# Score and centring handshake split per PSUM bank, with the start-up order of the Activation and Vector queues rearranged

A Trainium2 kernel in raw Bass, reviewed for correctness before it was run.

## The reference

~~~python
import numpy as np
import jax
import jax.numpy as jnp
def _softmax(x, axis=-1):
    return jax.nn.softmax(x, axis=axis)
def _gelu(x):
    return jax.nn.gelu(x, approximate=True)
def _silu(x):
    return jax.nn.silu(x)
def _sigmoid(x):
    return jax.nn.sigmoid(x)
def _layernorm(x, axis=-1, eps=1e-05):
    m = jnp.mean(x, axis=axis, keepdims=True)
    v = jnp.var(x, axis=axis, keepdims=True)
    return (x - m) / jnp.sqrt(v + eps)
def _scatter_add(tgt, idx, src, axis=0):
    return tgt.at[idx].add(src)
def _segment_sum(src, seg, n):
    return jax.ops.segment_sum(src, seg, n)
kernel_name = 'mk_flamingo_gated_d1_seqx_r4_1e13eb'
def setup_inputs(seed: int=0):
    np.random.seed(seed)
    _w = jnp.asarray
    def _rec_inputs():
        import jax
        import jax.numpy as jnp
        _rk = jax.random.key(seed)
        x = -0.0002928 + 1 * jax.random.normal(jax.random.fold_in(_rk, 1), (2, 1024, 256), jnp.float32)
        _lenS = 1024 - jax.random.randint(jax.random.fold_in(_rk, 7), (2,), 0, max(1, 1024 // 4) + 1, jnp.int32)
        _lenS2 = 77 - jax.random.randint(jax.random.fold_in(_rk, 8), (2,), 0, max(1, 77 // 4) + 1, jnp.int32)
        _ctx_1024P = jax.random.normal(jax.random.fold_in(_rk, 11), (2, 16, 256), jnp.float32)
        _ctx_1024c = jax.random.dirichlet(jax.random.fold_in(_rk, 511), 0.3 * jnp.ones((16,), jnp.float32), (2, 77))
        _ctx_1024t = jnp.einsum('bsk,bkd->bsd', _ctx_1024c, _ctx_1024P)
        _ctx_1024t = _ctx_1024t * jax.lax.rsqrt(jnp.mean(jnp.square(_ctx_1024t)) + 1e-12) * 0.953939
        ctx_1024 = -1.52775e-05 + 0.999936 * (_ctx_1024t + 0.3 * jax.random.normal(jax.random.fold_in(_rk, 611), (2, 77, 256), jnp.float32))
        _g = jax.random.normal(jax.random.fold_in(_rk, 9001), (2, 1), jnp.float32)
        _g = jnp.sign(_g) * jnp.maximum(jnp.abs(_g), 1.0) + (_g == 0) * 1.0
        g_xattn = _g[0]
        g_ffn = _g[1]
        return (x, ctx_1024, g_xattn, g_ffn)
    x, ctx_1024, g_xattn, g_ffn = _rec_inputs()
    def _L0_xattn_setup():
        import jax, jax.numpy as jnp
        import numpy as np
        DIM = 256
        NUM_HEADS = 8
        HEAD_DIM = 64
        INNER = NUM_HEADS * HEAD_DIM
        key = jax.random.key(seed)
        ks = jax.random.split(key, 7)
        B, N, M = (8, 128, 1024)
        x = jax.random.normal(ks[0], (B, N, DIM), dtype=jnp.float32)
        context = jax.random.normal(ks[1], (B, M, DIM), dtype=jnp.float32)
        s_in = 1.0 / np.sqrt(DIM)
        s_inner = 1.0 / np.sqrt(INNER)
        Wq = jax.random.normal(ks[2], (DIM, INNER), dtype=jnp.float32) * s_in
        Wk = jax.random.normal(ks[3], (DIM, INNER), dtype=jnp.float32) * s_in
        Wv = jax.random.normal(ks[4], (DIM, INNER), dtype=jnp.float32) * s_in
        Wo = jax.random.normal(ks[5], (INNER, DIM), dtype=jnp.float32) * s_inner
        bo = jax.random.normal(ks[6], (DIM,), dtype=jnp.float32) * 0.01
        return {'x': x, 'context': context, 'Wq': Wq, 'Wk': Wk, 'Wv': Wv, 'Wo': Wo, 'bo': bo}
    _L0_xattn_all = _L0_xattn_setup()
    _L0_xattn_in = {k: v for k, v in _L0_xattn_all.items() if k in ('Wq', 'Wk', 'Wv', 'Wo', 'bo')}
    del _L0_xattn_all
    def _L0_ffn_setup():
        import jax, jax.numpy as jnp
        import numpy as np
        def fixed_quant(x, width, frac_width):
            scale = jnp.float32(2.0 ** frac_width)
            imax = jnp.float32(2 ** (width - 1) - 1)
            imin = jnp.float32(-2 ** (width - 1))
            return jnp.clip(jnp.round(x * scale), imin, imax) / scale
        IN_F, HID_F, OUT_F = (256, 1024, 256)
        B, S = (4, 512)
        ACT_Q = (8, 4)
        W_Q = (8, 6)
        BIAS_Q = (8, 6)
        def quantized_linear(x, w, b):
            xq = fixed_quant(x, *ACT_Q)
            wq = fixed_quant(w, *W_Q)
            bq = fixed_quant(b, *BIAS_Q)
            return jnp.einsum('bsi,oi->bso', xq, wq) + bq
        def quantized_relu(x):
            return jax.nn.relu(fixed_quant(x, *ACT_Q))
        key = jax.random.key(seed)
        k_x, k_w1, k_b1, k_w2, k_b2 = jax.random.split(key, 5)
        x = jax.random.normal(k_x, (B, S, IN_F), dtype=jnp.float32)
        w1 = jax.random.normal(k_w1, (HID_F, IN_F), dtype=jnp.float32) / np.sqrt(IN_F)
        b1 = jax.random.normal(k_b1, (HID_F,), dtype=jnp.float32) / np.sqrt(IN_F)
        w2 = jax.random.normal(k_w2, (OUT_F, HID_F), dtype=jnp.float32) / np.sqrt(HID_F)
        b2 = jax.random.normal(k_b2, (OUT_F,), dtype=jnp.float32) / np.sqrt(HID_F)
        return {'x': x, 'w1': w1, 'b1': b1, 'w2': w2, 'b2': b2}
    _L0_ffn_all = _L0_ffn_setup()
    _L0_ffn_in = {k: v for k, v in _L0_ffn_all.items() if k in ('w1', 'b1', 'w2', 'b2')}
    del _L0_ffn_all
    return {'x': x, 'ctx_1024': ctx_1024, 'g_xattn': g_xattn, 'g_ffn': g_ffn, 'L0_xattn_Wq': _L0_xattn_in['Wq'], 'L0_xattn_Wk': _L0_xattn_in['Wk'], 'L0_xattn_Wv': _L0_xattn_in['Wv'], 'L0_xattn_Wo': _L0_xattn_in['Wo'], 'L0_xattn_bo': _L0_xattn_in['bo'], 'L0_ffn_w1': _L0_ffn_in['w1'], 'L0_ffn_b1': _L0_ffn_in['b1'], 'L0_ffn_w2': _L0_ffn_in['w2'], 'L0_ffn_b2': _L0_ffn_in['b2']}
def reference(x, ctx_1024, g_xattn, g_ffn, L0_xattn_Wq, L0_xattn_Wk, L0_xattn_Wv, L0_xattn_Wo, L0_xattn_bo, L0_ffn_w1, L0_ffn_b1, L0_ffn_w2, L0_ffn_b2):
    import jax
    import jax.numpy as jnp
    def _L0_xattn_ref(x, context, Wq, Wk, Wv, Wo, bo):
        import jax, jax.numpy as jnp
        import numpy as np
        DIM = 256
        NUM_HEADS = 8
        HEAD_DIM = 64
        INNER = NUM_HEADS * HEAD_DIM
        B, N, _ = x.shape
        M = context.shape[1]
        scale = HEAD_DIM ** (-0.5)
        q = (x @ Wq).reshape(B, N, NUM_HEADS, HEAD_DIM).transpose(0, 2, 1, 3)
        k = (context @ Wk).reshape(B, M, NUM_HEADS, HEAD_DIM).transpose(0, 2, 1, 3)
        v = (context @ Wv).reshape(B, M, NUM_HEADS, HEAD_DIM).transpose(0, 2, 1, 3)
        attn = jax.nn.softmax(jnp.einsum('bhnd,bhmd->bhnm', q, k) * scale, axis=-1)
        out = jnp.einsum('bhnm,bhmd->bhnd', attn, v)
        out = out.transpose(0, 2, 1, 3).reshape(B, N, INNER)
        return out @ Wo + bo
    def _L0_ffn_ref(x, w1, b1, w2, b2):
        import jax, jax.numpy as jnp
        import numpy as np
        def fixed_quant(x, width, frac_width):
            scale = jnp.float32(2.0 ** frac_width)
            imax = jnp.float32(2 ** (width - 1) - 1)
            imin = jnp.float32(-2 ** (width - 1))
            return jnp.clip(jnp.round(x * scale), imin, imax) / scale
        IN_F, HID_F, OUT_F = (256, 1024, 256)
        B, S = (4, 512)
        ACT_Q = (8, 4)
        W_Q = (8, 6)
        BIAS_Q = (8, 6)
        def quantized_linear(x, w, b):
            xq = fixed_quant(x, *ACT_Q)
            wq = fixed_quant(w, *W_Q)
            bq = fixed_quant(b, *BIAS_Q)
            return jnp.einsum('bsi,oi->bso', xq, wq) + bq
        def quantized_relu(x):
            return jax.nn.relu(fixed_quant(x, *ACT_Q))
        h = quantized_linear(x, w1, b1)
        h = quantized_relu(h)
        out = quantized_linear(h, w2, b2)
        return out
    x = x + jnp.tanh(g_xattn[0]) * _L0_xattn_ref(_layernorm(x, axis=-1), ctx_1024, L0_xattn_Wq, L0_xattn_Wk, L0_xattn_Wv, L0_xattn_Wo, L0_xattn_bo)
    x = x + jnp.tanh(g_ffn[0]) * _L0_ffn_ref(_layernorm(x, axis=-1), L0_ffn_w1, L0_ffn_b1, L0_ffn_w2, L0_ffn_b2)
    return x
_drawn_inputs = setup_inputs
def setup_inputs(seed=0):
    import zlib
    import numpy as np
    out = dict(_drawn_inputs(seed))
    spreads = {}
    factors = {'L0_xattn_bo': 4.159}
    for name, (base, spread) in spreads.items():
        noise = np.random.default_rng([zlib.crc32(name.encode()), seed]).standard_normal(out[name].shape)
        drawn = base * np.exp(spread * noise) if base else spread * noise
        out[name] = jnp.asarray(drawn.astype(out[name].dtype))
    for name, factor in factors.items():
        out[name] = (out[name] * factor).astype(out[name].dtype)
    return out
~~~

## The kernel before

This version passed the check below.

Parts that the change does not touch are left out, as marked.

~~~python
from contextlib import ExitStack
import concourse.bass as bass
from concourse import mybir
ALU = mybir.AluOpType
ACT = mybir.ActivationFunctionType
AX = mybir.AxisListType
F32 = mybir.dt.float32
BF16 = mybir.dt.bfloat16
F32R = mybir.dt.float32r
I8 = mybir.dt.int8
P = 128
B, N, D = 2, 1024, 256
M = 77
H, HD = 8, 64
INNER = H * HD
F = 1024
DK = D // P
PAIRS = H // 2
HALF = H // 2 * M
HM = H * M
MP = 2 * M
MW = 80
HMP = H * MW
MC = HMP // P
FC = F // P
TB = N // P
TILES = B * TB
TP = TILES // 2
SCALE = float(HD) ** -0.5
EPS = 1e-5
AQ, WQ = 16.0, 64.0
WARM = 6
FIRST_OF = tuple(range(0, TILES, 2))
BIAS_IN = {TILES - 5: (TILES - 9, TILES - 8), TILES - 4: (TILES - 7, TILES - 6), TILES - 3: (TILES - 5, TILES - 4),
           TILES - 2: (TILES - 3,), TILES - 1: (TILES - 2,)}
K_LAST = TILES - 4
HEAD0 = 1
WIN = 32
FLANK = WIN // 2
WINDOWS = HMP // 2 // WIN
EVEN = ((0, 0), (1, 0), (2, 0), (3, 1)), ((4, 1), (5, 2), (2, 1), (7, 2)), ((8, 3), (9, 3), (6, 2), (7, 3))
ODD = ((2, 0), (3, 1), (0, 0), (1, 0)), ((2, 1), (7, 2), (4, 1), (5, 2)), ((6, 2), (7, 3), (8, 3), (9, 3))
assert HEAD0 + M <= MW and HMP % P == 0 and 2 * MW == 5 * WIN and P == 4 * WIN
PARTS = ((0, 0), (0, 1), (1, 0))
def flamingo_kernel(nc, x, ctx_in, g_xattn, g_ffn, wq, wk, wv, wo, bo, w1, b1, w2, b2, out):
    x_v = x.rearrange("b (p t) d -> p b t d", p=P)
    out_v = out.rearrange("b (p t) d -> p b t d", p=P)
    with ExitStack() as stack:
        def sb(name, shape, dt=F32):
            return stack.enter_context(nc.sbuf_tensor(name, shape, dt))
        def ps(name, shape):
            return stack.enter_context(nc.psum_tensor(name, shape, F32))
        def sem(name):
            return stack.enter_context(nc.semaphore(name))
        def words_of(name, shape):
            with nc.sbuf_tensor(name + "_words", shape, F32R) as words:
# ... lines 57 to 97 left out
        xT = sb("xT", [P, 2, 2, DK, P], F32R)
        mx = sb("mx", [P, 2, H])
        probs_words, probs = words_of("probs", [P, 2, HMP])
        den = sb("den", [P, 2, H])
# ... lines 102 to 122 left out
        tr_banks = tr_ps[:, :].rearrange("p (a m) -> p a m", a=2)
        sc_v = sc_ps[:, :, 0:HALF].rearrange("p a (h m) -> p a h m", m=M)
        yT_last = {T: sc_ps[:, T % 2, 0:P // 2] for T in range(TILES - 4, TILES)}
        ffn_last = {TILES - 5: of_ps[:, 0, 0:D], TILES - 4: tr_ps[:, 0:D], TILES - 3: tr_ps[:, 512:512 + D],
# ... lines 127 to 131 left out
        def values_of(j):
            return vz[:, :, 2 * j:2 * j + 2, FLANK + HEAD0:FLANK + HEAD0 + M].rearrange("p b c m -> p c b m")
        def probs_v(T):
            return probs[:, T % 2, :].rearrange("p (h m) -> p h m", m=MW)[:, :, HEAD0:HEAD0 + M]
        k_banks = tr_banks, sc_ps
# ... lines 137 to 143 left out
        def a_part(a, half):
            return a.rearrange("p (q j m) -> p q j m", q=2, m=M)[:, :, 2 * half:2 * half + 2, :]
        a_units = ((0, 0), (1, 0), (0, 1), (1, 1))
        def u_of(b, n, part):
            first, end = ((0, 2), (3, 5), (2, 3))[n]
            return u_sb[:, part, MC * b + first:MC * b + end, :].rearrange("p c n -> p (c n)")
        u_banks = {(0, 0): h_ps[:, 0, :], (0, 1): h_ps[:, 1, :], (0, 2): ffn_ps,
                   (1, 0): h_ps[:, 0, :], (1, 1): h_ps[:, 1, :], (1, 2): ffn_ps}
        x_in = [sem(f"x_in{j}") for j in range(5)]
        ctx_in_sb = sem("ctx_in_sb")
        wk_in = [sem(f"wk_in{c}") for c in range(DK)]
# ... lines 155 to 161 left out
        wqT_psum, wqT_even, wqT_odd = sem("wqT_psum"), sem("wqT_even"), sem("wqT_odd")
        a_psum, a_high, a_ready = sem("a_psum"), sem("a_high"), sem("a_ready")
        a1_copied, a1_high, a1_low = sem("a1_copied"), sem("a1_high"), sem("a1_low")
        u_copied, u_low_pool = sem("u_copied"), sem("u_low_pool")
# ... lines 166 to 171 left out
        st1_done, mv1_ready, ve1_ready, rstd1_ready = (sem(n) for n in (
            "st1_done", "mv1_ready", "ve1_ready", "rstd1_ready"))
        xn_first, xn_ready, xT_psum, xT_high, xT_ready = sem("xn_first"), sem("xn_ready"), sem("xT_psum"), sem("xT_high"), sem("xT_ready")
        scores_ready, max_ready, centered, exp_done = sem("scores_ready"), sem("max_ready"), sem("centered"), sem("exp_done")
        den_ready, rden_ready, probs_ready = sem("den_ready"), sem("rden_ready"), sem("probs_ready")
        pT_psum, pT_high, pT_low = sem("pT_psum"), sem("pT_high"), sem("pT_low")
# ... lines 178 to 186 left out
        block = stack.enter_context(nc.Block())
        def live(T):
            return 0 <= T < TILES
        @block.sync
        def _(sp):
            sp.dma_start(ctx_sb[:, 0, :], ctx_in[0, :, :]).then_inc(ctx_in_sb, 16)
            sp.dma_start(wk_sb[:, 0, :], wk[0:P, :]).then_inc(wk_in[0], 16)
            sp.dma_start(wq_sb[:, :, :], wq.rearrange("(c p) n -> p c n", p=P)).then_inc(wq_in, 16)
            sp.dma_start(x_sb[:, 0:2, :], x_v[:, 0, 0:2, :]).then_inc(x_in[0], 16)
            sp.dma_start(wv_sb[:, :, :], wv.rearrange("(c p) n -> p c n", p=P)).then_inc(wv_in, 16)
            sp.dma_start(x_sb[:, 2:4, :], x_v[:, 0, 2:4, :]).then_inc(x_in[1], 16)
            sp.dma_start(x_sb[:, 4:6, :], x_v[:, 0, 4:6, :]).then_inc(x_in[2], 16)
            sp.dma_start(wo_sb[:, :, :], wo.rearrange("(c p) n -> p c n", p=P)).then_inc(wo_in, 16)
            sp.dma_start(bo_sb[:, :], bo.rearrange("(a n) -> a n", a=1)).then_inc(bo_in, 16)
            sp.dma_start(g_sb[:, 0:1], g_xattn.rearrange("(a n) -> a n", a=1).to_broadcast([P, 1])).then_inc(g_in, 16)
            sp.dma_start(g_sb[:, 1:2], g_ffn.rearrange("(a n) -> a n", a=1).to_broadcast([P, 1])).then_inc(g_in, 16)
            sp.dma_start(w1_sb[:, :, :].rearrange("p (q e) d -> p q e d", e=2),
                         w1.rearrange("(q p e) d -> p q e d", p=P, e=2)).then_inc(w1_in, 16)
            sp.dma_start(x_sb[:, 6:8, :], x_v[:, 0, 6:8, :]).then_inc(x_in[3], 16)
            sp.dma_start(b1_sb[:, :].rearrange("p (q e) -> p q e", e=2),
                         b1.rearrange("(q p e) -> p q e", p=P, e=2)).then_inc(b1_in, 16)
            sp.dma_start(b2_sb[:, :], b2.rearrange("(a n) -> a n", a=1).to_broadcast([P, D])).then_inc(b2_in, 16)
            sp.dma_start(x_sb[:, 8:16, :], x_v[:, 1, :, :]).then_inc(x_in[4], 16)
            sp.dma_start(w2_sb[:, :, :], w2.rearrange("(c p) n -> p c n", p=P)).then_inc(w2_in, 16)
            for p in range(TP - 1):
                b, t = 2 * p // TB, 2 * p % TB
                sp.wait_ge(result_ready, 2 * p + 2)
                sp.dma_start(out_v[:, b, t:t + 2, :], x_sb[:, 2 * p:2 * p + 2, :]).then_inc(stored, 16)
            for T in range(TILES - 2, TILES):
                sp.wait_ge(result_ready, T + 1)
                sp.dma_start(out_v[:, T // TB, T % TB, :], x_sb[:, T, :]).then_inc(stored, 16)
            sp.wait_ge(stored, 16 * (TP + 1))
        @block.gpsimd
        def _(pool):
# ... lines 221 to 227 left out
            nc.gpsimd.memset(mhalf[:, :], -0.5).then_inc(consts, 1)
            def rstd_first(first, end):
                t = slice(first, end)
                pool.wait_ge(mv1_ready, end)
                if first == 0:
                    pool.wait_ge(consts, 3)
                nc.gpsimd.tensor_scalar(ve1[:, t], mv1[:, t, 1], EPS, 1.0, ALU.add, ALU.mult).then_inc(ve1_ready, 1)
                pool.wait_ge(ve1_ready, len([T for T in FIRST_OF if T <= first]))
                nc.gpsimd.tensor_tensor(rstd1[:, t], ve1[:, t], mhalf[:, 0:end - first], ALU.pow).then_inc(rstd1_ready, end - first)
            def softmax_scale(T):
                pool.wait_ge(rden_ready, T + 1)
                nc.gpsimd.tensor_tensor(probs_v(T), probs_v(T), rden[:, T % 2, :].unsqueeze(2).to_broadcast([P, H, M]),
                                        ALU.mult).then_inc(probs_ready, 1)
            def normalise_second(T):
# ... lines 242 to 260 left out
            def a1_parts(c):
# ... lines 262 to 264 left out
                nc.gpsimd.tensor_tensor(a_sb[:, 1, 1, c, :], a1_whole[:, c, :], a_sb[:, 0, 1, c, :].bitcast(F32),
                                        ALU.subtract).then_inc(a1_low, 1)
            def u_low(b, n):
                pool.wait_ge(u_high, 3 * b + n + 1)
                pool.wait_ge(u_copied, 1 if b == 0 else 2 + n)
                nc.gpsimd.tensor_tensor(u_of(b, n, 1), u_whole[:, n, :], u_of(b, n, 0).bitcast(F32),
                                        ALU.subtract).then_inc(u_low_pool, 1)
            def bias_parts():
                pool.wait_ge(bo_in, 16)
                nc.gpsimd.tensor_copy(bo_parts[:, 0, :], bo_sb[:, :]).then_inc(bo_high, 1)
                pool.wait_ge(bo_high, 1)
                nc.gpsimd.tensor_tensor(bo_parts[:, 1, :], bo_sb[:, :], bo_parts[:, 0, :].bitcast(F32),
                                        ALU.subtract).then_inc(bo_low, 1)
            def bias_rows(b):
                if b == 0:
# ... lines 280 to 314 left out
            for s in range(TILES):
                if live(s - 1):
                    normalise_second(s - 1)
                if live(s + 2):
                    softmax_scale(s + 1)
                if s == 0:
                    a1_parts(1)
                if s % 2 == 1 and s < TILES - 4:
                    rstd_first(s + 3, s + 5)
                if s == 1:
                    output_bias()
                if s in (2, 3):
                    u_low(1, s - 2)
                if s == 6:
                    bias_rows(1)
                if s >= 4:
                    hidden_widen(s - 4, 0)
                    hidden_widen(s - 4, 1)
                for T in BIAS_IN.get(s, (s - 4,) if live(s - 4) else ()):
                    add_bias(T)
            normalise_second(TILES - 1)
            hidden_widen(K_LAST + 1, 0)
            add_bias(TILES - 1)
            hidden_widen(K_LAST + 2, 0)
            hidden_widen(K_LAST + 3, 0)
        @block.scalar
        def _(act):
            def xT_copy(T):
                act.wait_ge(xT_psum, T + 1)
                nc.scalar.copy(xT[:, T % 2, 0, :, :].rearrange("p c n -> p (c n)"), xT_ps).then_inc(xT_high, 1)
            def minus_centred(T):
                act.wait_ge(mv1_ready, T + 1)
                act.wait_ge(xT_psum, T - 1)
                nc.scalar.activation(xn[:, T % 2, :], x_sb[:, T, :], ACT.Identity, bias=mv1[:, T, 0:1],
                                     scale=-1.0).then_inc(xn_ready, 1)
            def exponentials(T):
                act.wait_ge(rstd1_ready, T + 1)
                act.wait_ge(centered, T + 1)
                nc.scalar.activation(probs_v(T), probs_v(T), ACT.Exp, scale=rstd1[:, T:T + 1]).then_inc(exp_done, 1)
            def a_copy(n):
                c, half = a_units[n]
                act.wait_ge(a_psum, n + 1)
                nc.scalar.copy(a_part(a_sb[:, 0, 0, c, :], half), a_psum_of(c, half, 0)).then_inc(a_high, 1)
            def a1_copy(n):
                c, half = a_units[n]
                act.wait_ge(a_psum, n + 1)
                if half == 1:
                    act.wait_ge(a_ready, n + 1)
                nc.scalar.copy(a_part(a1_whole[:, c, :], half), a_psum_of(c, half, 1)).then_inc(a1_copied, 1)
            def u_copy_whole(b, n):
                act.wait_ge(u_psum, 3 * b + n + 1)
                if (b, n) == (1, 1):
                    act.wait_ge(u_low_pool, 1)
                nc.scalar.copy(u_whole[:, n, :], u_banks[b, n]).then_inc(u_copied, 1)
            def u_copy(b, n):
                act.wait_ge(u_psum, 3 * b + n + 1)
                nc.scalar.copy(u_of(b, n, 0), u_banks[b, n]).then_inc(u_high, 1)
            def pT_copy(T):
                act.wait_ge(pT_psum, T + 1)
                nc.scalar.copy(pT[:, T % 2, 0, :], pT_ps).then_inc(pT_high, 1)
            def hidden_round(k, n):
                p, half = k // 2, k % 2
                act.wait_ge(hid_psum, 2 * k + n + 1)
                if k == K_LAST + 2:
# ... lines 379 to 407 left out
                for e in range(2):
                    nc.scalar.activation(dst[:, e, :, :], src[:, e, :, :], ACT.Copy, scale=1 / (WQ * AQ)).then_inc(w2T_ready, 1)
            act.dma_start(ctx_sb[:, 1, :], ctx_in[1, :, :]).then_inc(ctx_in_sb, 16)
            act.dma_start(wk_sb[:, 1, :], wk[P:2 * P, :]).then_inc(wk_in[1], 16)
            act.wait_ge(ctxT_psum, 1)
            nc.scalar.copy(ctxT[:, :, :].rearrange("p c n -> p (c n)"), sc_ps[:, 0, 0:DK * MP]).then_inc(ctxT_ready, 1)
            act.wait_ge(k_psum, 1)
            nc.scalar.copy(kT[:, 0:2, :], k_banks[0][:, :, 0:MP]).then_inc(k01_ready, 1)
            for j in range(0, PAIRS, 2):
                act.wait_ge(wqT_psum, j + 1)
                nc.scalar.activation(wqT[:, j, :], q_banks[j], ACT.Copy, scale=-SCALE).then_inc(wqT_even, 1)
            a_copy(0)
            a1_copy(0)
            a_copy(1)
            a1_copy(1)
            a_copy(2)
            a_copy(3)
            for T in range(2):
                act.wait_ge(xT_psum, 2)
                nc.scalar.copy(xT[:, T, 0, :, :].rearrange("p c n -> p (c n)"), of_ps[:, 0, D * T:D * T + D]).then_inc(xT_high, 1)
            a1_copy(2)
            a1_copy(3)
            act.wait_ge(vz_zero, 1)
            act.wait_ge(v_psum, 1)
            nc.scalar.copy(values_of(0), values_psum(0)).then_inc(v01_ready, 1)
            minus_centred(2)
            minus_centred(3)
            act.wait_ge(v_psum, 2)
            nc.scalar.copy(values_of(1), values_psum(1)).then_inc(v23_ready, 1)
            xT_copy(2)
            exponentials(0)
            u_copy(0, 0)
            u_copy(0, 1)
            u_copy_whole(0, 1)
            u_copy(0, 2)
            minus_centred(4)
            act.wait_ge(g_in, 32)
            nc.scalar.activation(tg[:, :], g_sb[:, :], ACT.Tanh).then_inc(tg_ready, 1)
            for s in range(TILES):
                if live(s + 1):
                    exponentials(s + 1)
                pT_copy(s)
                if live(s + 3):
                    xT_copy(s + 3)
                if s in (3, 4):
                    rowsT_second(s - 2)
                if live(s + 4) and s > 0:
                    minus_centred(s + 4)
                if s in (2, 5):
                    rowsT_second(s - 2)
                if s == 0:
                    round_weights(w1_in, w1_sb, w1q, w1_rounded)
                if s == 1:
                    w1T_copy()
                if s == 4:
                    act.wait_ge(b1_ready, 1)
                if s >= 4:
                    hidden_round(s - 4, 0)
                if s >= 6:
                    rowsT_second(s - 2)
                if s >= 4:
                    hidden_round(s - 4, 1)
                if s == 2:
                    for n in range(2):
                        u_copy(1, n)
                        u_copy_whole(1, n)
                if s == 3:
                    u_copy(1, 2)
                    round_weights(w2_in, w2_sb, w2q, w2_rounded)
                if s == 5:
                    w2T_copy()
            hidden_round(K_LAST, 0)
            hidden_round(K_LAST, 1)
            rowsT_second(TILES - 2)
            hidden_round(K_LAST + 1, 0)
            rowsT_second(TILES - 1)
            hidden_round(K_LAST + 2, 0)
            hidden_round(K_LAST + 3, 0)
        @block.vector
        def _(dve):
            nc.vector.memset(vz[:, :, :, :], 0.0).then_inc(vz_zero, 1)
            for i in range(2):
                pads = probs[:, i, :].rearrange("p (h m) -> p h m", m=MW)
                nc.vector.memset(pads[:, :, HEAD0 + M:MW], 0.0).then_inc(pad_set, 1)
                nc.vector.memset(pads[:, 1:H, 0:HEAD0], 0.0).then_inc(pad_set, 1)
                nc.vector.memset(pads[:, 0, 0:HEAD0], 1.0).then_inc(pad_set, 1)
            def stats_first(first, end):
                dve.wait_ge(x_in[min(first, TB) // 2], 16)
                for T in range(first, end):
                    nc.vector.bn_stats(st1[:, T, :], x_sb[:, T, :]).then_inc(st1_done, 1)
                for T in range(first, end):
                    dve.wait_ge(st1_done, T + 1)
                    nc.vector.bn_aggr(mv1[:, T, :], st1[:, T, :]).then_inc(mv1_ready, 1)
            def center(T):
                i = T % 2
                dve.wait_ge(scores_ready, T + 1)
                nc.vector.tensor_reduce(mx[:, i, :].rearrange("p (a h) -> p a h", a=2), sc_v, AX.X,
                                        ALU.max).then_inc(max_ready, 1)
                dve.wait_ge(max_ready, T + 1)
                if T >= 2:
                    dve.wait_ge(pT_psum, T - 1)
                nc.vector.tensor_tensor(probs_v(T).rearrange("p (a h) m -> p a h m", a=2), sc_v,
                                        mx[:, i, :].rearrange("p (a h) -> p a h", a=2).unsqueeze(3)
                                        .to_broadcast([P, 2, H // 2, M]), ALU.subtract).then_inc(centered, 1)
            def denominators(T):
                i = T % 2
                dve.wait_ge(exp_done, T + 1)
                nc.vector.tensor_reduce(den[:, i, :], probs_v(T), AX.X,
                                        ALU.add).then_inc(den_ready, 1)
                dve.wait_ge(den_ready, T + 1)
                nc.vector.reciprocal(rden[:, i, :], den[:, i, :]).then_inc(rden_ready, 1)
            def a_low(n):
                c, half = a_units[n]
                dve.wait_ge(a_high, n + 1)
                if half == 0:
                    dve.wait_ge(a1_copied, n + 1)
                nc.vector.tensor_tensor(a_part(a_sb[:, 1, 0, c, :], half), a_psum_of(c, half, 0),
                                        a_part(a_sb[:, 0, 0, c, :], half).bitcast(F32), ALU.subtract).then_inc(a_ready, 1)
            def u_low(b, n):
                dve.wait_ge(u_high, 3 * b + n + 1)
                nc.vector.tensor_tensor(u_of(b, n, 1), u_banks[b, n], u_of(b, n, 0).bitcast(F32), ALU.subtract).then_inc(u_ready, 1)
            def rowsT_low(T):
                i = T % 2
                dve.wait_ge(xT_high, T + 1)
                nc.vector.tensor_tensor(xT[:, i, 1, :, :].rearrange("p c n -> p (c n)"), xT_ps,
                                        xT[:, i, 0, :, :].rearrange("p c n -> p (c n)").bitcast(F32),
                                        ALU.subtract).then_inc(xT_ready, 1)
            def probsT_low(T):
                dve.wait_ge(pT_high, T + 1)
                if live(T + 3):
                    dve.wait_ge(xT_high, T + 4)
                nc.vector.tensor_tensor(pT[:, T % 2, 1, :], pT_ps, pT[:, T % 2, 0, :].bitcast(F32),
                                        ALU.subtract).then_inc(pT_low, 1)
            def residual(T):
                dve.wait_ge(attn_psum, T + 1)
                nc.vector.scalar_tensor_tensor(out=x_sb[:, T, :], in0=attn_ps, scalar=tg[:, 0:1], in1=x_sb[:, T, :],
                                               op0=ALU.mult, op1=ALU.add).then_inc(x1_ready, 1)
            def stats_second(T):
                dve.wait_ge(x1_ready, T + 1)
                nc.vector.bn_stats(st2[:, T % 2, :], x_sb[:, T, :]).then_inc(st2_done, 1)
                dve.wait_ge(st2_done, T + 1)
                nc.vector.bn_aggr(mv2[:, T % 2, :], st2[:, T % 2, :]).then_inc(mv2_ready, 1)
            def result(T):
                dve.wait_ge(bias_added, T + 1)
                dve.wait_ge(ffn_psum, T + 1)
                nc.vector.scalar_tensor_tensor(out=x_sb[:, T, :], in0=ffn_of(T), scalar=tg[:, 1:2], in1=x_sb[:, T, :],
                                               op0=ALU.mult, op1=ALU.add).then_inc(result_ready, 1)
            def hidden_round(k):
                dve.wait_ge(hid_psum, 2 * k + 2)
                if k == K_LAST + 1:
                    dve.wait_ge(hid_ready, 2 * K_LAST)
                else:
                    dve.wait_ge(hid_ready_dve, k - K_LAST)
                for c in range(2):
                    chunk = 4 * (k % 2) + 2 + c
                    ins = nc.vector.tensor_scalar(hid_q[:, (2 * k + 1) % 4, D * c:D * c + D], h_ps[:, 1, D * c:D * c + D],
                                                  b1z[:, chunk:chunk + 1], 0.0, ALU.add, ALU.max)
                ins.then_inc(hid_rounded_dve, 1)
            def hidden_widen(k, n):
                if k == K_LAST:
                    dve.wait_ge(hid_rounded, 2 * k + n + 1)
                else:
                    dve.wait_ge(hid_rounded_dve, k - K_LAST)
                c = 4 * (k % 2) + 2 * n
                nc.vector.tensor_copy(hid[:, k // 2, c:c + 2, :, :].rearrange("p c i r -> p (c i r)"),
                                      hid_q[:, (2 * k + n) % 4, :]).then_inc(hid_ready_dve, 1)
            for j in range(1, PAIRS, 2):
                dve.wait_ge(wqT_psum, j + 1)
                nc.vector.tensor_scalar(wqT[:, j, :], q_banks[j], -SCALE, 1.0, ALU.mult, ALU.mult).then_inc(wqT_odd, 1)
            dve.wait_ge(k_psum, 2)
            nc.vector.tensor_copy(kT[:, 2:4, :], k_banks[1][:, :, 0:MP]).then_inc(k23_ready, 1)
            stats_first(0, 2)
            for T in range(2):
                dve.wait_ge(mv1_ready, T + 1)
                nc.vector.tensor_scalar(xn[:, T, :], x_sb[:, T, :], mv1[:, T, 0:1], -1.0, ALU.subtract,
                                        ALU.mult).then_inc(xn_first, 1)
            for n in range(len(a_units)):
                a_low(n)
            dve.wait_ge(xT_high, 2)
            nc.vector.tensor_tensor(xT[:, :, 1, :, :].rearrange("p i c n -> p i (c n)"),
                                    of_ps[:, 0, :].rearrange("p (i n) -> p i n", i=2),
                                    xT[:, :, 0, :, :].rearrange("p i c n -> p i (c n)").bitcast(F32),
                                    ALU.subtract).then_inc(xT_ready, 2)
            stats_first(2, 4)
            center(0)
            rowsT_low(2)
            stats_first(4, 5)
            denominators(0)
            u_low(0, 0)
            center(1)
            u_low(0, 2)
            stats_first(5, 6)
            dve.wait_ge(tg_ready, 1)
            for s in range(TILES):
                if live(s - 1):
                    residual(s - 1)
                    stats_second(s - 1)
                if live(s + 1):
                    denominators(s + 1)
                probsT_low(s)
                if live(s + 3):
                    rowsT_low(s + 3)
                if s == 4:
                    u_low(1, 2)
                if live(s - 6):
                    result(s - 6)
                if 1 <= s and live(s + 5):
                    stats_first(s + 5, s + 6)
                if live(s + 2):
                    center(s + 2)
            residual(TILES - 1)
            stats_second(TILES - 1)
            last = (TILES - 1) % 2
            dve.wait_ge(mv2_ready, TILES)
            nc.vector.tensor_scalar(ve2[:, last, :], mv2[:, last, 1:2], EPS, 1.0 / (AQ * AQ), ALU.add, ALU.mult).then_inc(ve2_dve, 1)
            nc.vector.tensor_scalar(nm2[:, last, :], mv2[:, last, 0:1], -1.0, 1.0, ALU.mult, ALU.mult).then_inc(ve2_dve, 1)
            hidden_widen(K_LAST, 0)
            result(TILES - 6)
            hidden_widen(K_LAST, 1)
            hidden_round(K_LAST + 1)
            hidden_widen(K_LAST + 1, 1)
            result(TILES - 5)
            hidden_round(K_LAST + 2)
            hidden_widen(K_LAST + 2, 1)
            result(TILES - 4)
            hidden_round(K_LAST + 3)
# ... lines 634 to 637 left out
        def _(pe):
# ... lines 639 to 654 left out
            def score_weights(c, half):
                for j in range(2 * half, 2 * half + 2):
                    for q in range(2):
                        rows, at = slice(HD * q, HD * q + HD), MP * (j % 2)
                        ins = nc.tensor.matmul(a_banks[c, half][:, q, at:at + MP], wqT[rows, j, P * c:P * c + P],
                                               kT[rows, j, :], start=True, stop=True, tile_position=(HD * q, 0))
                ins.then_inc(a_psum, 1)
            def output_window(b, q, w, j):
                rows, at = slice(HD * q, HD * q + HD), FLANK + WIN * w - MW * j
                chunk, row = (WINDOWS * q + w) // 4, WIN * ((WINDOWS * q + w) % 4)
                bank, col = ((0, 0), (0, D), (2, 0), (1, 0), (1, D))[chunk]
                two = w % 5 == 2
                return nc.tensor.matmul(u_banks[b, bank][row:row + WIN, col:col + D], vz[rows, b, j, at:at + WIN],
                                        wo_sb[rows, j, :], start=not two or j % 2 == 0, stop=not two or j % 2 == 1,
                                        tile_position=(HD * q, row))
            def output_weights(b):
                for r in range(3):
                    if (b, r) == (0, 1):
                        pe.wait_ge(v23_ready, 1)
                    for i in range(4):
                        even = output_window(b, 0, *EVEN[r][i])
                        odd = output_window(b, 1, *ODD[r][i])
                even.then_inc(u_psum, 1)
                odd.then_inc(u_psum, 2)
            def probsT_read(T):
                pe.wait_ge(pT_low, T + 1)
            def rowsT(T):
                pe.wait_ge(xn_ready, T - 1)
                pe.wait_ge(xT_ready, T)
                if T >= 4:
                    probsT_read(T - 4)
                for c in range(DK):
                    ins = nc.tensor.transpose(xT_ps[:, P * c:P * c + P].bitcast(F32R), xn_words[:, T % 2, P * c:P * c + P],
                                              ident_r[:, :])
                ins.then_inc(xT_psum, 1)
            def scores(T):
                pe.wait_ge(xT_high, T + 1)
                if T >= 1:
                    pe.wait_ge(centered, T)
                if T == TB:
                    pe.wait_ge(a1_high, DK)
                    pe.wait_ge(a1_low, DK)
                for p, q in PARTS:
                    if q == 1 and T == 0:
                        pe.wait_ge(a_ready, len(a_units))
                    if p == 1:
                        pe.wait_ge(xT_ready, T + 1)
                    for c in range(DK):
                        for a in range(2):
                            first, last = (c, p, q) == (0, *PARTS[0]), (c, p, q) == (DK - 1, *PARTS[-1])
                            ins = nc.tensor.matmul(sc_ps[:, a, 0:HALF], xT[:, T % 2, p, c, :],
                                                   a_sb[:, q, T // TB, c, HALF * a:HALF * a + HALF], start=first, stop=last)
                ins.then_inc(scores_ready, 1)
            def probsT(T):
                pe.wait_ge(probs_ready, T + 1)
                if T > 0:
                    probsT_read(T - 1)
                else:
                    pe.wait_ge(pad_set, 6)
                pe.wait_ge(xT_ready, min(T + 3, TILES))
                for c in range(MC):
                    ins = nc.tensor.transpose(pT_ps[:, P * c:P * c + P].bitcast(F32R), probs_words[:, T % 2, P * c:P * c + P],
                                              ident_r[:, :])
                ins.then_inc(pT_psum, 1)
            def attend(T):
                pe.wait_ge(pT_high, T + 1)
                if T > 0:
                    pe.wait_ge(x1_ready, T)
                if 1 < T < TILES - 2:
                    pe.wait_ge(x2T_ready, T - 1)
                if T == 0:
                    pe.wait_ge(u_high, 3)
                    pe.wait_ge(bo_rows, 1)
                if T == TB:
                    pe.wait_ge(u_ready, 3)
                    pe.wait_ge(u_low_pool, 3)
                    pe.wait_ge(bo_rows, 2)
                for p, q in PARTS:
                    if p == 1:
                        pe.wait_ge(pT_low, T + 1)
                    if T == 0 and q == 1:
                        pe.wait_ge(u_ready, 2)
                        pe.wait_ge(u_low_pool, 1)
                    for c in range(MC):
                        first, last = (c, p, q) == (0, *PARTS[0]), (c, p, q) == (MC - 1, *PARTS[-1])
                        ins = nc.tensor.matmul(attn_ps, pT[:, T % 2, p, P * c:P * c + P], u_sb[:, q, MC * (T // TB) + c, :],
                                               start=first, stop=last)
                ins.then_inc(attn_psum, 1)
            def quantisedT(T):
                pe.wait_ge(yq_ready, T + 1)
                if T not in yT_last:
                    pe.wait_ge(x1_ready, T + 2)
                else:
                    pe.wait_ge(centered, TILES)
                    if T - 2 in yT_last:
                        pe.wait_ge(x2T_ready, T - 1)
                ins = nc.tensor.transpose(yT_of(T).bitcast(BF16), yq[:, T % 2, :].bitcast(BF16), ident_b[:, :])
                ins.then_inc(yT_psum, 1)
            def hidden(k):
                p, half = k // 2, k % 2
                pe.wait_ge(x2T_ready, 2 * p + 2)
                if k == 0:
                    pe.wait_ge(w1T_ready, 2)
                    pe.wait_ge(u_high, 5)
                    pe.wait_ge(u_copied, 3)
                for n in range(2):
                    if k > K_LAST + 1:
                        pe.wait_ge(*((hid_rounded, K_LAST + k + 1) if n == 0 else (hid_rounded_dve, k - K_LAST - 1)))
                    elif k > 0:
                        pe.wait_ge(hid_rounded, 2 * k + n - 1)
                    for c in range(2):
                        chunk = 4 * half + 2 * n + c
                        for d in range(DK):
                            ins = nc.tensor.matmul(h_ps[:, n, D * c:D * c + D], w1T[:, d, P * chunk:P * chunk + P],
                                                   x2T[:, p, d, :, :].rearrange("p i r -> p (i r)"),
                                                   start=(d == 0), stop=(d == DK - 1))
                    ins.then_inc(hid_psum, 1)
            def ffn_half(T, half):
                p, i = T // 2, T % 2
                k = 2 * p + half
# ... lines 775 to 832 left out
            for j in range(2):
                pe.wait_ge(wqT_even, j + 1)
                pe.wait_ge(wqT_odd, j + 1)
                for c in range(DK):
                    if (j, c) == (0, 1):
                        pe.wait_ge(k23_ready, 1)
                    score_weights(c, j)
            pe.wait_ge(a_ready, 1)
            pe.wait_ge(a1_copied, 1)
            for T in range(2):
# ... lines 843 to 848 left out
            keysT(wv_sb, v_psum, (0, 1), v_banks[0])
            pe.wait_ge(a_high, len(a_units))
            pe.wait_ge(a_ready, 2)
            pe.wait_ge(a1_copied, 2)
            scores(0)
# ... lines 854 to 861 left out
            for s in range(TILES):
                if live(s + 3):
                    rowsT(s + 3)
                probsT(s)
# ... lines 866 to 876 left out
                if s >= 6:
                    ffn_out(s - 6)
                if live(s + 2):
                    scores(s + 2)
                attend(s)
# ... lines 882 to 897 left out
_INS = ['x', 'ctx_1024', 'g_xattn', 'g_ffn', 'L0_xattn_Wq', 'L0_xattn_Wk', 'L0_xattn_Wv', 'L0_xattn_Wo', 'L0_xattn_bo',
        'L0_ffn_w1', 'L0_ffn_b1', 'L0_ffn_w2', 'L0_ffn_b2']
_OUTS = [((2, 1024, 256), 'float32')]
def kernel(**inputs):
# ... lines 902 to 907 left out
    for name in _INS:
        a = _np.ascontiguousarray(inputs[name])
        arrays[f"in_{name}_dram"] = a
        args.append(nc.dram_tensor(f"in_{name}_dram", a.shape, _mybir.dt.from_np(a.dtype), kind="ExternalInput").ap())
    for i, (shape, dtype) in enumerate(_OUTS):
        dt = _mybir.dt.from_np(_np.dtype(dtype))
        args.append(nc.dram_tensor(f"out_{i}_dram", shape, dt, kind="ExternalOutput").ap())
    flamingo_kernel(nc, *args)
    r = _run(nc, [arrays], core_ids=[0])
    got = tuple(r.results[0][f"out_{i}_dram"] for i in range(len(_OUTS)))
    return got[0]
~~~

## The change

The change lets Vector begin the softmax maxima and subtraction on the first four heads while TensorE is still computing the other four. `scores` now finishes one PSUM bank at a time, and `scores_ready`, `max_ready` and `centered` count two per tile instead of one. The first two tiles are centred bank by bank, and later tiles keep the two-bank instructions. Around the pipeline fill, the first exponentials, `xT_copy(3)`, `pT_copy(0)` and the first statistics are reordered so that Activation and Vector wait less before the steady loop.

~~~diff
--- before.py
+++ after.py
@@ -348,9 +348,9 @@
                 nc.scalar.activation(xn[:, T % 2, :], x_sb[:, T, :], ACT.Identity, bias=mv1[:, T, 0:1],
                                      scale=-1.0).then_inc(xn_ready, 1)
             def exponentials(T):
                 act.wait_ge(rstd1_ready, T + 1)
-                act.wait_ge(centered, T + 1)
+                act.wait_ge(centered, 2 * T + 2)
                 nc.scalar.activation(probs_v(T), probs_v(T), ACT.Exp, scale=rstd1[:, T:T + 1]).then_inc(exp_done, 1)
             def a_copy(n):
                 c, half = a_units[n]
                 act.wait_ge(a_psum, n + 1)
@@ -430,25 +430,29 @@
             act.wait_ge(vz_zero, 1)
             act.wait_ge(v_psum, 1)
             nc.scalar.copy(values_of(0), values_psum(0)).then_inc(v01_ready, 1)
             minus_centred(2)
-            minus_centred(3)
             act.wait_ge(v_psum, 2)
             nc.scalar.copy(values_of(1), values_psum(1)).then_inc(v23_ready, 1)
+            exponentials(0)
             xT_copy(2)
-            exponentials(0)
+            minus_centred(3)
             u_copy(0, 0)
             u_copy(0, 1)
             u_copy_whole(0, 1)
             u_copy(0, 2)
             minus_centred(4)
             act.wait_ge(g_in, 32)
             nc.scalar.activation(tg[:, :], g_sb[:, :], ACT.Tanh).then_inc(tg_ready, 1)
             for s in range(TILES):
+                if s == 0:
+                    xT_copy(3)
+                    pT_copy(0)
                 if live(s + 1):
                     exponentials(s + 1)
-                pT_copy(s)
-                if live(s + 3):
+                if s > 0:
+                    pT_copy(s)
+                if s > 0 and live(s + 3):
                     xT_copy(s + 3)
                 if s in (3, 4):
                     rowsT_second(s - 2)
                 if live(s + 4) and s > 0:
@@ -491,25 +495,31 @@
                 nc.vector.memset(pads[:, :, HEAD0 + M:MW], 0.0).then_inc(pad_set, 1)
                 nc.vector.memset(pads[:, 1:H, 0:HEAD0], 0.0).then_inc(pad_set, 1)
                 nc.vector.memset(pads[:, 0, 0:HEAD0], 1.0).then_inc(pad_set, 1)
             def stats_first(first, end):
-                dve.wait_ge(x_in[min(first, TB) // 2], 16)
                 for T in range(first, end):
+                    dve.wait_ge(x_in[min(T, TB) // 2], 16)
                     nc.vector.bn_stats(st1[:, T, :], x_sb[:, T, :]).then_inc(st1_done, 1)
                 for T in range(first, end):
                     dve.wait_ge(st1_done, T + 1)
                     nc.vector.bn_aggr(mv1[:, T, :], st1[:, T, :]).then_inc(mv1_ready, 1)
-            def center(T):
-                i = T % 2
-                dve.wait_ge(scores_ready, T + 1)
-                nc.vector.tensor_reduce(mx[:, i, :].rearrange("p (a h) -> p a h", a=2), sc_v, AX.X,
-                                        ALU.max).then_inc(max_ready, 1)
-                dve.wait_ge(max_ready, T + 1)
+            def maxima(T, banks):
+                i, h = T % 2, slice(H // 2 * banks[0], H // 2 * banks[-1] + H // 2)
+                dve.wait_ge(scores_ready, 2 * T + banks[-1] + 1)
+                nc.vector.tensor_reduce(mx[:, i, h].rearrange("p (a h) -> p a h", a=len(banks)),
+                                        sc_v[:, banks[0]:banks[-1] + 1, :, :], AX.X, ALU.max).then_inc(max_ready, len(banks))
+            def subtract_maxima(T, banks):
+                i, h = T % 2, slice(H // 2 * banks[0], H // 2 * banks[-1] + H // 2)
+                dve.wait_ge(max_ready, 2 * T + banks[-1] + 1)
                 if T >= 2:
                     dve.wait_ge(pT_psum, T - 1)
-                nc.vector.tensor_tensor(probs_v(T).rearrange("p (a h) m -> p a h m", a=2), sc_v,
-                                        mx[:, i, :].rearrange("p (a h) -> p a h", a=2).unsqueeze(3)
-                                        .to_broadcast([P, 2, H // 2, M]), ALU.subtract).then_inc(centered, 1)
+                nc.vector.tensor_tensor(probs_v(T)[:, h, :].rearrange("p (a h) m -> p a h m", a=len(banks)),
+                                        sc_v[:, banks[0]:banks[-1] + 1, :, :],
+                                        mx[:, i, h].rearrange("p (a h) -> p a h", a=len(banks)).unsqueeze(3)
+                                        .to_broadcast([P, len(banks), H // 2, M]), ALU.subtract).then_inc(centered, len(banks))
+            def center(T, banks=(0, 1)):
+                maxima(T, banks)
+                subtract_maxima(T, banks)
             def denominators(T):
                 i = T % 2
                 dve.wait_ge(exp_done, T + 1)
                 nc.vector.tensor_reduce(den[:, i, :], probs_v(T), AX.X,
@@ -587,25 +597,30 @@
             nc.vector.tensor_tensor(xT[:, :, 1, :, :].rearrange("p i c n -> p i (c n)"),
                                     of_ps[:, 0, :].rearrange("p (i n) -> p i n", i=2),
                                     xT[:, :, 0, :, :].rearrange("p i c n -> p i (c n)").bitcast(F32),
                                     ALU.subtract).then_inc(xT_ready, 2)
-            stats_first(2, 4)
-            center(0)
+            stats_first(2, 3)
+            center(0, (0,))
+            center(0, (1,))
+            stats_first(3, 5)
+            denominators(0)
             rowsT_low(2)
-            stats_first(4, 5)
-            denominators(0)
+            stats_first(5, 6)
+            center(1, (0,))
             u_low(0, 0)
-            center(1)
+            center(1, (1,))
             u_low(0, 2)
-            stats_first(5, 6)
             dve.wait_ge(tg_ready, 1)
             for s in range(TILES):
                 if live(s - 1):
                     residual(s - 1)
                     stats_second(s - 1)
+                if s == 0:
+                    probsT_low(0)
                 if live(s + 1):
                     denominators(s + 1)
-                probsT_low(s)
+                if s > 0:
+                    probsT_low(s)
                 if live(s + 3):
                     rowsT_low(s + 3)
                 if s == 4:
                     u_low(1, 2)
@@ -688,24 +703,24 @@
                                               ident_r[:, :])
                 ins.then_inc(xT_psum, 1)
             def scores(T):
                 pe.wait_ge(xT_high, T + 1)
-                if T >= 1:
-                    pe.wait_ge(centered, T)
                 if T == TB:
                     pe.wait_ge(a1_high, DK)
                     pe.wait_ge(a1_low, DK)
-                for p, q in PARTS:
-                    if q == 1 and T == 0:
-                        pe.wait_ge(a_ready, len(a_units))
-                    if p == 1:
-                        pe.wait_ge(xT_ready, T + 1)
-                    for c in range(DK):
-                        for a in range(2):
+                for a in range(2):
+                    if T >= 1:
+                        pe.wait_ge(centered, 2 * T - 1 + a)
+                    for p, q in PARTS:
+                        if q == 1 and T == 0:
+                            pe.wait_ge(a_ready, len(a_units))
+                        if p == 1:
+                            pe.wait_ge(xT_ready, T + 1)
+                        for c in range(DK):
                             first, last = (c, p, q) == (0, *PARTS[0]), (c, p, q) == (DK - 1, *PARTS[-1])
                             ins = nc.tensor.matmul(sc_ps[:, a, 0:HALF], xT[:, T % 2, p, c, :],
                                                    a_sb[:, q, T // TB, c, HALF * a:HALF * a + HALF], start=first, stop=last)
-                ins.then_inc(scores_ready, 1)
+                    ins.then_inc(scores_ready, 1)
             def probsT(T):
                 pe.wait_ge(probs_ready, T + 1)
                 if T > 0:
                     probsT_read(T - 1)
@@ -744,9 +759,9 @@
                 pe.wait_ge(yq_ready, T + 1)
                 if T not in yT_last:
                     pe.wait_ge(x1_ready, T + 2)
                 else:
-                    pe.wait_ge(centered, TILES)
+                    pe.wait_ge(centered, 2 * TILES)
                     if T - 2 in yT_last:
                         pe.wait_ge(x2T_ready, T - 1)
                 ins = nc.tensor.transpose(yT_of(T).bitcast(BF16), yq[:, T % 2, :].bitcast(BF16), ident_b[:, :])
                 ins.then_inc(yT_psum, 1)
~~~

## The check

The check is the build for the chip, then a run in the instruction-level simulator with its race detector on. The run must end, and the outputs must be finite and agree with the reference within bounds. The ways it can end:

A. it passes
B. a data race: two accesses to the same memory (SBUF, PSUM or DRAM) that nothing orders, a PSUM bank conflict among them
C. a semaphore race: a wait that different increments can meet, or an increment or clear that is not ordered with a wait and can change what the wait sees
D. deadlock or hang: instructions wait on each other for ever, whether the build finds the cycle, the simulator stops, or the run times out
E. NaN or inf turns up in an output or on the way
F. wrong values: finite, but they differ from the reference by more than the check allows
G. a read of memory that was never written or still holds another tile's data, or an access out of bounds
H. the build refuses the kernel: no space, an operand or instruction that the hardware rules do not allow, or a check of the builder such as low-precision accumulation
I. the chip stops the program with an error

## The review, before the run

**Semaphore counts.** Each tile adds 2 to `scores_ready` (one per `a`), and 2 to `max_ready` and `centered` through `len(banks)`.
- `maxima` waits for `2 * T + banks[-1] + 1`. That is 1 and 2 for tile 0, 3 and 4 for tile 1, and 2T+2 afterwards, so it matches.
- `scores(T)` waits for `centered` at 2T-1 before bank 0 and 2T before bank 1. These are exactly the two halves of tile T-1.
- `exponentials` waits for 2T+2, and `quantisedT` waits for 32, which equals 16 tiles times 2.
- Each of the three has one producing engine. A wait on one of them in a left-out line would need the same scaling; none is visible.

**Score banks.** Matmuls for one `a` are now contiguous, with one `start` and one `stop` per bank. TensorE writing bank 1 while Vector reads bank 0 touches different banks. `sc_v[:, banks[0]:banks[-1] + 1, :, :]` keeps each split reduce inside its own bank. The `mx` and `probs` slices by `h` agree in shape. Safe.

**Statistics.** `stats_first(3, 5)` spans two loads, and the wait is now per tile (`x_in[min(T, TB) // 2]`). `mv1_ready` still rises in tile order. `xn_ready` still comes from tiles 2, 3, 4 in that order.

**Deadlock.** `exponentials(0)` needs `centered` 2 and `rstd1_ready` 1, and Vector supplies the former before it waits on `exp_done`. `xT_copy(3)` needs `rowsT(3)`, which needs `rowsT_low(2)` and `minus_centred(3)`; both come earlier in their queues. `probsT_low(0)` needs `pT_high` 1 and `xT_high` 4, and Activation issues both before `exponentials(1)`. No cycle found.

**SBUF reuse.** `xT_copy(3)` overwrites `xT[:, 1, 0]`, last read by `scores(1)`. Its wait for `xT_psum` 4 lies behind `scores(1)` in TensorE order. Safe.

**Transpose banks: the doubtful place.** `pT_ps` is 640 fp32 columns, more than one 512-column bank. Its fifth chunk must lie in a second bank. The existing guards show that `xT_ps` shares a bank with it.
- `probsT` waits on `xT_ready`, although it writes other columns than `rowsT_low` reads.
- `probsT_low` waits for `xT_high` T+4, a read held back for another read.
- `rowsT` waits on `probsT_read(T - 4)`.

These waits only make sense for bank ownership. The Trainium skill's PSUM page says two engines on the same bank and quadrant collide even at disjoint columns.

In the old Activation loop, `pT_copy(s)` came before `xT_copy(s + 3)`. The wait `act.wait_ge(pT_psum, T + 1)` therefore also kept the xT read behind TensorE's `probsT(s)` writes. That queue order was the only guard for this pair.

The new code at `s == 0` issues `xT_copy(3)` and then `pT_copy(0)`. `xT_copy(3)` now waits only for `xT_psum` 4, which `rowsT(3)` raises. TensorE's next call after `rowsT(3)` is `probsT(0)`, which waits for `probs_ready` 1, `pad_set` 6 and `xT_ready` 3. `xT_ready` 3 is `rowsT_low(2)`, so it covers the read of tile 2, not tile 3. `probs_ready` 1 descends from `exponentials(0)`, which Activation issues before `xT_copy(3)`. Nothing makes TensorE wait for `xT_high` 4 before it writes.

So Activation's read of `xT_ps` for tile 3 and TensorE's write of the fifth chunk of `pT_ps` for tile 0 are unordered in one bank and on the same partitions. The columns differ, so the values may be right, but it is a bank conflict. For `s > 0` the old order remains and the guard holds. A `pe.wait_ge(xT_high, 4)` in `probsT(0)` would close it.

This place deserves the least trust. The main uncertainty is whether the detector judges by ordering or by actual overlap. In time, the u copies ahead of `xT_copy(3)` could push it past `probsT(0)`.

**Numerics.** The products and their order within each bank are unchanged.

A 0.24, B 0.66, C 0.02, D 0.04, E 0.005, F 0.015, G 0.01, H 0.01, I 0.00
Forecast: B.

## The result

The version failed with a data race.

~~~text
PsumBankConflict: PSUM bank conflict (core 0): PE WRITE(tr_ps) and the earlier Activation READ(tr_ps) both use PSUM bank 3, partitions 0-31, and nothing orders them: the earlier instruction is Activation instruction #29 and engine PE is only synchronized with Activation instructions through #22. Two engines may not access one 2048-byte PSUM bank within the same 32-partition quadrant at the same time, reads included and whether or not their bytes overlap (here partitions 0-127 on Activation and 0-127 on PE): the bank is one single-ported RAM per partition and the hardware does not arbitrate. On trn2 the NEFF runs to completion and NRT reports TRAINIUM_NC_ERROR_TYPE_PSUM_COLLISION (NRT_EXEC_COMPLETED_WITH_ERR, code 1004), a colliding read can return corrupted data and a colliding Activation or DVE write is mostly dropped; measured for every pairing of a PE write, an Activation read or write and a DVE read or write in one block, clean across quadrants and across banks. Order the two with a semaphore wait, or put them on different banks. (neuron-cc's scheduler fences such pairs, in a pass concourse does not run; Tile serializes the accesses to each PSUM bank.)
Prior Instruction I-473 : ACT TensorCopy wait:S[xT_psum]>=4 out=[dt.float32r@xT_set+512:[[1024, 128], [1, 256]]] in=[dt.float32@tr_ps_set+640:[[1024, 128], [1, 256]]]  update:S[xT_high]++1
Current Instruction I-1427 :  PE Matmult out=[dt.float32r@tr_ps_set+512:[[1024, 128], [1, 128]]] in=[dt.float32r@ident_r_set:[[128, 128], [1, 128]], dt.float32r@probs_words_set+512:[[1280, 128], [1, 128]]] start_tensor_calc=True stop_tensor_calc=True is_transpose=True tile_size=(128, 128) tile_position=(0, 0)  update:S[pT_psum]++1
~~~

## The repair

A later version passed the same check. Against the failing version:

~~~diff
--- before.py
+++ after.py
@@ -439,20 +439,20 @@
             u_copy(0, 0)
             u_copy(0, 1)
             u_copy_whole(0, 1)
             u_copy(0, 2)
             minus_centred(4)
             act.wait_ge(g_in, 32)
             nc.scalar.activation(tg[:, :], g_sb[:, :], ACT.Tanh).then_inc(tg_ready, 1)
             for s in range(TILES):
                 if s == 0:
+                    pT_copy(0)
                     xT_copy(3)
-                    pT_copy(0)
                 if live(s + 1):
                     exponentials(s + 1)
                 if s > 0:
                     pT_copy(s)
                 if s > 0 and live(s + 3):
                     xT_copy(s + 3)
                 if s in (3, 4):
                     rowsT_second(s - 2)
                 if live(s + 4) and s > 0:
~~~

## Why

**The fault.** The start-up lines moved in Activation's loop leave two accesses to one PSUM bank unordered:

`if s == 0:`
`    xT_copy(3)`
`    pT_copy(0)`

Both buffers live in `tr_ps`. The tool gives the Activation read as `tr_ps_set+640`, 256 columns, so columns 640 to 895. It gives the PE write as `tr_ps_set+512`, 128 columns, so 512 to 639. With 512 fp32 columns to a bank, both lie in the second bank of `tr_ps`, which the tool calls bank 3. No column is shared.

**Who the two are.** The read waits for `xT_psum` >= 4. In `xT_copy(T)` the wait is `T + 1`, so this is `xT_copy(3)`. The write reads `probs_words_set+512` and raises `pT_psum`. That is chunk c = 4, the last transpose in `probsT`, and the missing order places it in `probsT(0)`.

**What used to order them.** Before the change, Activation ran `pT_copy(s)` and then `xT_copy(s + 3)`. `pT_copy(0)` waits for `pT_psum` >= 1, which PE raises on the last transpose of `probsT(0)`. The read for tile 3 therefore came after that write through the wait of `pT_copy(0)` and queue order. With the two swapped, the read's own wait reaches no further on PE than `rowsT(3)`.

**What PE waits for.** PE runs `rowsT(3)` and then `probsT(0)`. Between them they make four distinct waits, of which three tie PE to late Activation work, directly or through other engines:
- `xn_ready` >= 2 covers `minus_centred(3)`.
- `xT_ready` >= 3 covers `rowsT_low(2)`, and through it `xT_copy(2)`.
- `probs_ready` >= 1 covers `exponentials(0)`.
- `pad_set` involves only Vector.

None of them covers `xT_copy(3)`. The tool's numbers agree. Counting Activation's queue from its two `dma_start` calls as #1 and #2, `exponentials(0)` is #20, `xT_copy(2)` is #21, `minus_centred(3)` is #22 and `xT_copy(3)` is #29. The message says Activation #29 and "only synchronized with Activation instructions through #22".

**The repair.** Its only effective change puts `pT_copy(0)` before `xT_copy(3)` at `s == 0`. The read is again behind `pT_psum` >= 1, so it cannot start before `probsT(0)` has finished writing. This cures the fault, because it restores a real semaphore order between the two engines. Both copies still precede `exponentials(1)`, so the earlier issue that the change wanted is kept, and `probsT_low(0)` still finds `xT_high` 4 ahead of `denominators(1)`.

**Not involved.** The per-bank counts of `scores_ready`, `max_ready` and `centered`, the new matmul order in `scores`, the per-tile input waits in `stats_first` and the other moved calls are unchanged in the version that passed.

**Not settled.** The failing run shows one report, and nothing shown tells whether the two accesses would overlap in time on hardware. The review's alternative, `pe.wait_ge(xT_high, 4)` in `probsT(0)`, would also order the pair in the failing queue order, since the own wait of `xT_copy(3)` is for `rowsT(3)`, which PE runs earlier. It is not run.

## On a chip

Yes, if the two accesses meet in time. The Trainium skill's PSUM page reports that a TensorE write against a ScalarE read in one bank and quadrant raises the collision error even at disjoint columns, that the run ends with status 1004, and that colliding reads mostly return wrong data, here the high part of tile 3's `xT`. How often they would meet is not shown.

## The review in hindsight

The review was right in letter, pair and mechanism. The deciding step was asking what the old queue order had been doing: "That queue order was the only guard for this pair." It then went through each wait of `probsT(0)` and saw that `xT_ready` 3 covers the read of tile 2, not tile 3.

It also deduced the shared bank without the declarations. `pT_ps` needs 640 columns, and waits such as `dve.wait_ge(xT_high, T + 4)` hold one read behind another, which bank ownership explains. The tool's offsets, 512 and 640 in `tr_ps`, confirm this.

It kept 0.24 for a pass because it was unsure whether the detector judges ordering or actual overlap in time. The message answers that: it reports that "nothing orders them". Its words "whether or not their bytes overlap" settle that disjoint columns are no excuse.

## What to carry to other kernels

When two calls on one engine's queue are swapped, list what the wait of the call that used to come first gave to the other. A wait can order a later instruction that never names its semaphore. Check PSUM accesses by bank and quadrant rather than by columns: a tile wider than 512 fp32 columns spills into a second bank and meets whatever is kept there. For each pair on different engines in one bank, name the semaphore that orders them, and count which trip its value covers.
